# A change to a kernel

A Trainium2 kernel in raw Bass. Each change is traced through the code before it is run; then its result is given, and at the end why.

## The inputs

From the reference program:

~~~python
kernel_name = 'mk_metaformer_d1_conv_nchw256_r4_a75307'
~~~

The reference program's inputs, by name, type and shape:

~~~text
x: float32 [32, 64, 56, 56]
L0_conv_weight: float32 [64, 64, 3, 3]
L0_conv_gamma: float32 [64]
L0_conv_beta: float32 [64]
L0_ffn_Wr: float32 [64, 8]
L0_ffn_br: float32 [8]
L0_ffn_W1: float32 [8, 64, 64]
L0_ffn_b1: float32 [8, 64]
L0_ffn_g1: float32 [8, 64]
L0_ffn_be1: float32 [8, 64]
L0_ffn_m1: float32 [8, 64]
L0_ffn_v1: float32 [8, 64]
L0_ffn_W2: float32 [8, 64, 64]
L0_ffn_b2: float32 [8, 64]
L0_ffn_g2: float32 [8, 64]
L0_ffn_be2: float32 [8, 64]
L0_ffn_m2: float32 [8, 64]
L0_ffn_v2: float32 [8, 64]
L0_ffn_Wo: float32 [8, 64, 64]
L0_ffn_bo: float32 [8, 64]
~~~

## The kernel

This version passes the check below. Parts that the changes do not touch are left out, as marked.

~~~python
from contextlib import ExitStack
import concourse.bass as bass
from concourse import mybir
F32 = mybir.dt.float32
F32R = mybir.dt.float32r
F16 = mybir.dt.float16
BF16 = mybir.dt.bfloat16
I32 = mybir.dt.int32
ALU = mybir.AluOpType
ACT = mybir.ActivationFunctionType
AX = mybir.AxisListType
P = 128
B, C, H, W = 32, 64, 56, 56
# ... lines 14 to 24 stand in the diff
NG = BG * W
QUADS = E // 4
UNITS = G * QUADS
POINTS = 6
LN_EPS, BN1_EPS, BNF_EPS = 1e-5, 1e-5, 1e-3
EXP_MASK = 0x7F800000
SQRT2 = 2.0 ** 0.5
class Schedule:
    def __init__(self, t, x1, centre, power, var, root, square, inv, logits, gate, turn, wb):
# ... lines 34 to 59 stand in the diff
        wr = sb("wr", [P, E], F32)
        brb = sb("brb", [W, 2, E], F32)
        bias = sb("bias", [P, 2, PAIRS], F32)
        negb2 = sb("negb2", [P, PAIRS], F32)
        expert_const = sb("expert_const", [C, P], F32)
        gate_w = sb("gate_w", [C, C], F32)
        wT = sb("wT", [C, W], F32)
        bn = sb("bn", [P, 17], F32)
        SCALE, OFFSET, SW, OFFSET1 = bn[:, 0:1], bn[:, 1:2], bn[:, 2:3], bn[:, 16:17]
        gb = sb("gb", [P, 2], F32)
        fold = ExitStack()
        rows = sb("rows", [P, 4, E * C], F32, fold)
        cols = sb("cols", [P, 6, 2, PAIRS], F32, fold)
        wraw = sb("wraw", [P, E, C], F32, fold)
        w2raw = sb("w2raw", [P, PAIRS, C], F32, fold)
        c2sel = sb("c2sel", [P, PAIRS, 2, 2 * E], F32, fold)
        tmp = sb("tmp", [P, 2, E * C], F32, fold)
        fold.close()
# ... lines 78 to 91 stand in the diff
        o = sb("o", [P, B, W], F32)
        t = sb("t", [P, G, NG], F32)
        xc = sb("xc", [P, 2, STEPS, 2, NG], F32)
        spread = sb("spread", [P, STEPS, 2, NG], F32)
        rs = sb("rs", [P, NG], F32)
        sq = sb("sq", [P, NG], F32)
        vareps = sb("vareps", [P, NG], F32)
        upper = sb("upper", [P, NG], F32)
        placed = sb("placed", [C, PAIRS * 2, W], F32)
# ... lines 101 to 108 left out
        ps = ctx.enter_context(nc.psum_tensor("ps", [P, 8, 512], F32))
        L1_BANKS, L2_BANKS, ACC_BANKS = 0, (2, 4), 6
        s_cw = sem("s_cw")
        s_ffn = sem("s_ffn")
        s_w2 = sem("s_w2")
        s_const = sem("s_const")
        s_zero = sem("s_zero")
        s_dve = sem("s_dve")
        f_pool = sem("f_pool")
        f_act = sem("f_act")
        f_dve = sem("f_dve")
# ... lines 120 to 132 stand in the diff
        t_done = sem("t_done")
        x1_done = sem("x1_done")
        centre_done = sem("centre_done")
        xc_kept = sem("xc_kept")
        xc_done = sem("xc_done")
        var_done = sem("var_done")
        var_read = sem("var_read")
        root_steps = sem("root_steps")
        root_done = sem("root_done")
# ... lines 142 to 147 left out
        logits_done = sem("logits_done")
# ... lines 149 to 164 left out
        z2_full = [sem(f"z2_full{i}") for i in range(2)]
        v_done = [sem(f"v_done{i}") for i in range(2)]
        centre_free = sem("centre_free")
        logits_free = sem("logits_free")
        turn_free = sem("turn_free")
        wb_free = sem("wb_free")
        l1_free = sem("l1_free")
        l2_free = sem("l2_free")
        l3_free = sem("l3_free")
        l3_done = sem("l3_done")
        upper_done = sem("upper_done")
# ... lines 176 to 184 stand in the diff
        STEADY = Schedule(
            t=(12, 15, 18, 21), x1=(20, 24, 26, 32), centre=(31, 43), power=(33, 45),
            var=52, root=54, square=57, inv=(60, 62), logits=87, gate=90, turn=93, wb=95)
        AHEAD = Schedule(
            t=(0, 0, 0, 0), x1=(0, 0, 0, 0), centre=(1, 2), power=(1, 2),
            var=3, root=3, square=3, inv=(3, 3), logits=5, gate=5, turn=5, wb=5)
        def places_at(when, h):
            return [g for g in range(len(when)) if when[g] == h]
        def body_of_chunks(chunk):
            for k in range(RP):
                chunk(k, k % 2, k == 0, min(RP - 1 - k, 2))
        def prep_point(prep, k, s, left, half):
            if left:
                prep(STEADY, k + 1, 1 - s, half + HALVES)
            if left > 1:
                prep(STEADY, k + 2, s, half)
        def prep_ahead(prep):
            for h in range(AHEAD.logits):
                prep(AHEAD, 0, 0, h)
# ... lines 204 to 216 stand in the diff
                for s in stored:
                    sp.sem_inc(s, 16)
# ... lines 219 to 241 stand in the diff
                            sp.wait_ge(x_loaded[p], 32)
                        load_half(q, q, p)
                def spread_rs(q, s):
                    sp.wait_ge(rs_done, q + 1)
                    for i in range(2 * STEPS):
                        sp.dma_start(rs_rows[s, :, i // 2, i % 2], rs[32 * i:32 * i + 2, :]).then_inc(rs_kept, 16)
                    sp.wait_ge(rs_kept, 32 * STEPS * q + 32 * STEPS)
                    for p in range(STEPS):
                        for h in range(2):
                            sp.dma_start(spread[64 * h:64 * h + 64, p],
# ... lines 252 to 261 stand in the diff
                        sp.wait_ge(x1g_done, G * k + 2)
                        load_half(k + 2, s, 0)
                    if not first:
                        store(k - 1, G - 1)
                    if left > 1:
                        sp.wait_ge(x1g_done, G * k + G)
                        load_half(k + 2, s, 1)
                    if left:
                        spread_rs(k + 1, 1 - s)
                    for g in range(G - 1):
                        store(k, g)
                    if not left:
# ... lines 274 to 276 left out
                for s in stored:
                    sp.wait_ge(s, 32 * RP + 16)
            @block.gpsimd
            def _(pool):
                for s, n in (*((u, 1) for u in u_done), (feat_done, 1)):
                    pool.sem_inc(s, n)
                nc.gpsimd.memset(ident[:], 0.0).then_inc(s_const, 1)
                nc.gpsimd.memset(halves[:], 0.0).then_inc(s_const, 1)
                nc.gpsimd.memset(ones64[:], 0.0)
                nc.gpsimd.memset(var_ones[:], 0.0)
                pool.wait_ge(s_const, 2)
                nc.gpsimd.affine_select(out=ident[:], in_=ident[:], compare_op=ALU.not_equal, fill=1.0, base=0,
                                        pattern=[[-1, P]], channel_multiplier=1).then_inc(s_const, 1)
                for n, base in enumerate((0, C, -C)):
                    pool.wait_ge(s_const, 3 + n)
                    nc.gpsimd.affine_select(out=halves[:], in_=halves[:], compare_op=ALU.not_equal, fill=0.5, base=base,
                                            pattern=[[-1, P]], channel_multiplier=1).then_inc(s_const, 1)
                for h in range(2):
                    pool.wait_ge(s_const, 6 + h)
                    nc.gpsimd.memset(ones64[64 * h:64 * h + 64, 64 * h:64 * h + 64], 1.0 / C).then_inc(s_const, 1)
                for h in range(2):
# ... lines 298 to 303 stand in the diff
                    dma(cols[:, i, 0, :], vec.rearrange("(q two) h -> (two h) q", two=2), allow_slow_non_contiguous=True).then_inc(s_ffn, 16)
                for i, vec in enumerate((g2, v2, b2, m2, be2)):
                    for hi in range(2):
                        dma(cols[64 * hi:64 * hi + 64, i, 1, :], vec.rearrange("(t n) h -> t h n", t=2)[hi], allow_slow_non_contiguous=True).then_inc(s_ffn, 16)
                for hi in range(2):
                    dma(wraw[64 * hi:64 * hi + 64], W1.rearrange("e d h -> d e h")).then_inc(s_ffn, 16)
                    dma(wo[64 * hi:64 * hi + 64], Wo.rearrange("(t n) h c -> t h n c", t=2)[hi]).then_inc(s_ffn, 16)
                dma(gb[0:64, 1:2], beta.rearrange("(c o) -> c o", o=1)).then_inc(s_ffn, 16)
                dma(gb[64:128, 1:2], beta.rearrange("(c o) -> c o", o=1)).then_inc(s_ffn, 16)
                for hi in range(2):
                    dma(brb[:, hi, :], br.rearrange("(o e) -> o e", o=1).broadcast_to([W, E])).then_inc(s_ffn, 16)
                dma(w2raw[:], W2.rearrange("(q two) h k -> (two h) q k", two=2)).then_inc(s_w2, 16)
                pool.wait_ge(s_zero, 2)
                for hi in range(2):
                    dma(wr[64 * hi:64 * hi + 64, :], Wr).then_inc(s_ffn, 16)
                    dma(expert_const[E * hi:E * hi + E, 64 * hi:64 * hi + 64], bo).then_inc(s_w2, 16)
# ... lines 320 to 325 left out
                def inverse_root(var, first):
                    step(T.tensor_tensor(var, var, first, ALU.mult))
                    step(T.tensor_tensor(var, var, first, ALU.mult))
                    step(T.tensor_scalar(var, var, -0.5, 1.5, ALU.mult, ALU.add))
                    step(T.tensor_tensor(first, first, var, ALU.mult))
# ... lines 331 to 339 left out
                step(T.tensor_tensor(col(2), col(2), col(3), ALU.subtract))
                step(T.tensor_scalar(wr[:], wr[:], 1.0 / B, None, ALU.mult))
# ... lines 342 to 350 left out
                for n in range(PAIRS):
                    for hi in range(2):
                        half = slice(64 * hi, 64 * hi + 64)
                        e = PAIRS * hi + n
                        step(T.tensor_copy(c2sel[half, n].rearrange("p a e -> p (a e)")[:, e:e + 3 * E + 1:3 * E],
                                           bias[half, 1, n:n + 1].broadcast_to([C, 2])))
# ... lines 357 to 359 left out
                for hi in range(2):
                    half = slice(64 * hi, 64 * hi + 64)
                    step(T.tensor_tensor(w2[half], w2raw[half],
                                         row(2)[half].rearrange("p (q two k) -> p q two k", two=2, k=C)[:, :, hi, :], ALU.mult))
# ... lines 364 to 367 left out
                def feature(q, s):
                    for p in range(STEPS):
                        pool.wait_ge(u_done[p], q + 2)
                    pool.wait_ge(logits_done, q + 1)
                    nc.gpsimd.tensor_tensor(feat2[:], xc[:, s, 0], xc[:, s, 1], ALU.add).then_inc(p_feat, 1)
                    for n, half in enumerate((NG // 2, NG // 4)):
                        pool.wait_ge(p_feat, FEAT_STEPS * q + n + 1)
                        nc.gpsimd.tensor_tensor(feat2[:, :, 0:half], feat2[:, :, 0:half], feat2[:, :, half:2 * half], ALU.add).then_inc(p_feat, 1)
                    pool.wait_ge(p_feat, FEAT_STEPS * q + FEAT_STEPS)
                    nc.gpsimd.tensor_tensor(feat[:], feat2[:, :, 0:W], feat2[:, :, W:2 * W], ALU.add).then_inc(feat_done, 1)
                def add_const(k, s, g):
# ... lines 379 to 381 left out
                    images = slice(BG * g, BG * g + BG)
                    nc.gpsimd.tensor_tensor(o[:, images, :], xin[:, s, images, :], gconst[:, s:s + 1, :].broadcast_to([P, BG, W]),
                                            ALU.add).then_inc(x1g_done, 1)
                def add_upper(k, g):
                    pool.wait_ge(upper_done, G * k + g + 2)
# ... lines 387 to 389 left out
                def chunk(k, s, first, left):
                    for g in range(G - 1):
                        add_const(k, s, g)
                    if not first:
# ... lines 394 to 396 left out
                    if left:
                        for p in range(STEPS):
                            norm(k + 1, 1 - s, p)
                        feature(k + 1, 1 - s)
                    add_upper(k, 1)
                    add_upper(k, 2)
                    if not left:
                        add_upper(k, G - 1)
                for p in range(STEPS):
                    norm(0, 0, p)
                feature(0, 0)
# ... lines 408 to 449 stand in the diff
                    pe.wait_ge(u_done[g // 2], k + 2)
                    if i:
                        pe.wait_ge(h_done[0], unit + 1)
                    elif not (isinstance(k, int) and k == 0 and u == 0):
                        pe.wait_ge(h_done[1], unit)
                    pe.sem_inc(l1_free, 1)
                    for two in range(2):
                        for ab in range(2):
                            half = slice(64 * ab, 64 * ab + 64)
                            last = mm(ps[64 * two:64 * two + 64, L1_BANKS + ab, 0:NG], w1[half, P * q + C * two:P * q + C * two + C],
                                      xc[half, s, g // 2, ab ^ (g % 2), :], start=True, stop=True)
                    last.then_inc(z1_full[i], 1)
                def layer2(k, u, ab, first, left):
# ... lines 463 to 469 left out
                    if ab == 0 and u == 1 and left:
                        pe.wait_ge(var_read, k + 2)
                    if ab == 0 and u == UNITS - 1 and left:
                        pe.wait_ge(logits_read, k + 2)
                    if ab == 1 and left > 1 and u in (5, 7):
                        pe.wait_ge(xc_kept, STEPS * k + 2 * STEPS + (1 if u == 5 else 2))
                    pe.sem_inc(l2_free, 1)
                    for low, i in ((0, 0), (1, 1), (0, 1), (1, 0)):
                        rows_ = slice(64 * low, 64 * low + 64)
                        last = mm(ps[64 * i:64 * i + 64, L2_BANKS[ab] + low, 0:NG], w2[rows_, Q + QUADS * i, :],
                                  h[rows_, u % 2, i, ab, :], start=True, stop=True)
                    last.then_inc(z2_full[ab], 1)
                def layer3(k, u, d):
                    unit, g, Q = UNITS * k + u, u // QUADS, u % QUADS
                    if d == 0:
                        for ab in range(2):
                            pe.wait_ge(v_done[ab], unit + 2)
                        if Q == 0:
                            pe.wait_ge(out_done, G * k + g + 1)
                            pe.wait_ge(upper_done, G * k + g + 1)
                        pe.sem_inc(l3_free, 1)
                    for low, par in ((0, 0), (1, 1), (0, 1), (1, 0)):
                        rows_ = slice(64 * low, 64 * low + 64)
                        last = mm(ps[64 * par:64 * par + 64, ACC_BANKS + low, 0:NG], wo[rows_, 2 * Q + d, :],
                                  v[rows_, u % 2, par ^ (g % 2), d, :], start=(Q == 0 and d == 0), stop=(Q == QUADS - 1 and d == 1))
                    if d:
                        last.then_inc(l3_done, 1)
                def prep(at, q, s, h):
                    Y, Z = L2_BANKS
                    for p in places_at(at.centre, h):
                        pe.wait_ge(x1_done, G * q + 2 * p + 2 + G)
                        if at is AHEAD or isinstance(q, int) and q == 1:
# ... lines 502 to 505 left out
                        pe.sem_inc(centre_free, 1)
                        for low, high in ((0, 0), (1, 1), (0, 1), (1, 0)):
                            rows_ = slice(64 * low, 64 * low + 64)
                            g = 2 * p + (low ^ high)
                            last = mm(ps[64 * high:64 * high + 64, Z + low, 0:NG], centre64[rows_, :],
                                      xin[rows_, s, BG * g:BG * g + BG, :], start=True, stop=True)
                        last.then_inc(centre_done, 1)
                    if h == at.var:
                        pe.wait_ge(xc_done, STEPS * q + STEPS)
                        if at is STEADY:
                            pe.wait_ge(v_done[0], UNITS * (q - 1) + 2)
                        for i in range(2 * STEPS):
                            last = mm(ps[32 * i:32 * i + 32, Y, 0:NG], var_ones[:], spread[:, i // 2, i % 2, :], start=True, stop=True)
                        last.then_inc(var_done, 1)
                    if h == at.logits:
                        pe.wait_ge(feat_done, q + 2)
                        if at is STEADY:
# ... lines 523 to 525 left out
                        pe.sem_inc(logits_free, 1)
                        for par in range(2):
                            for low in range(2):
                                rows_ = slice(64 * low, 64 * low + 64)
                                last = mm(ps[0:W, Y + low, E * par:E * par + E], feat[rows_, par, :], wr[rows_, :], start=True, stop=True)
                        last.then_inc(logits_done, 1)
                    if h == at.turn:
                        pe.wait_ge(gate_done, q + 1)
                        if at is STEADY:
                            pe.wait_ge(v_done[0], UNITS * (q - 1) + UNITS - 1 + 2)
                        pe.sem_inc(turn_free, 1)
                        mm(ps[0:C, Y, 0:W], gate_w[:], ident[0:C, 0:W], start=True, stop=True).then_inc(wT_full, 1)
                    if h == at.wb:
                        pe.wait_ge(placed_done, q + 1)
                        pe.wait_ge(wT_done, q + 1)
                        pe.sem_inc(wb_free, 1)
                        for hi in range(2):
                            last = mm(ps[64 * hi:64 * hi + 64, Y + 1, 0:NG], to_half[:, hi, :], placed[:].rearrange("p a w -> p (a w)"),
                                      start=True, stop=True)
                        last.then_inc(wb_full, 1)
                        for par in range(2):
                            last = mm(ps[64 * par:64 * par + 64, Y, 0:W], expert_const[:, 64 * par:64 * par + 64], wT[:], start=True, stop=True)
                        last.then_inc(g_full, 1)
                def chunk(k, s, first, left):
                    for u in range(UNITS):
                        following = (k, s, u + 1) if u + 1 < UNITS else (k + 1, 1 - s, 0)
                        before = (k, u - 1) if u else (k - 1, UNITS - 1)
                        some_follows = left or u + 1 < UNITS
                        some_before = u or not first
                        if some_follows:
                            layer1(*following, 0)
                        prep_point(prep, k, s, left, POINTS * u)
                        layer2(k, u, 0, first, left)
                        prep_point(prep, k, s, left, POINTS * u + 1)
                        if some_before:
                            layer3(*before, 0)
                        prep_point(prep, k, s, left, POINTS * u + 2)
                        if some_follows:
                            layer1(*following, 1)
                        prep_point(prep, k, s, left, POINTS * u + 3)
                        layer2(k, u, 1, first, left)
                        prep_point(prep, k, s, left, POINTS * u + 4)
                        if some_before:
                            layer3(*before, 1)
                        prep_point(prep, k, s, left, POINTS * u + 5)
                    if not left:
# ... lines 572 to 575 left out
                for a in range(2):
                    for n in range(PAIRS):
                        last = mm(ps[0:2 * E, ACC_BANKS, C * a:C * a + C], c2sel[:, n, a, :], wo[:, n, :], start=(n == 0), stop=(n == PAIRS - 1))
                last.then_inc(s_pe, 1)
                for i in range(2):
                    layer1(0, 0, 0, i)
                prep_early(prep, 0, HALVES)
                pe.wait_ge(f_dve, 1)
                prep(AHEAD, 0, 0, AHEAD.logits)
# ... lines 585 to 619 stand in the diff
                    for var, first in ((rows[:, 1, :], tmp[:, 0, :]), (cols[:, 1], cols[:, 5]), (rows[:, 3, :], tmp[:, 1, :])):
                        A(first, var, ACT.Ln).then_inc(f_act, 1)
# ... lines 622 to 630 stand in the diff
                    unit, q = UNITS * k + u, u % QUADS + QUADS * i
                    act.wait_ge(z1_full[i], unit + 1)
                    if not (isinstance(k, int) and k == 0 and u == 0):
                        act.wait_ge(z2_full[1], unit)
                    A(h[:, u % 2, i], ps[:, L1_BANKS:L1_BANKS + 2, 0:NG], ACT.Relu, bias=bias[:, 0, q:q + 1]).then_inc(h_done[i], 1)
                def take_upper(k, g):
                    act.wait_ge(l3_done, UNITS * k + QUADS * g + QUADS + RING2)
                    if not (isinstance(k, int) and k == 0 and g == 0):
                        act.wait_ge(sum_done, G * k + g)
                    A(upper[:], ps[:, ACC_BANKS + 1, 0:NG], ACT.Copy).then_inc(upper_done, 1)
                def prep(at, q, s, h):
                    Y, Z = L2_BANKS
                    if h == at.gate:
                        act.wait_ge(gate_sub, q + 1)
                        A(gate_e[:], gate[:], ACT.Exp).then_inc(gate_exp, 1)
                    for p in places_at(at.centre, h):
                        act.wait_ge(centre_done, STEPS * q + p + 1)
                        A(xc[:, s, p], ps[:, Z:Z + 2, 0:NG], ACT.Copy).then_inc(xc_kept, 1)
                    for p in places_at(at.power, h):
                        act.wait_ge(xc_kept, STEPS * q + p + 1)
                        act.wait_ge(u_done[p], q + 1)
                        A(spread[:, p], xc[:, s, p], ACT.Square).then_inc(xc_done, 1)
                    for g in places_at(at.t, h):
                        act.wait_ge(x1_done, G * q + g + 1)
                        yq = y[:, q, BG * g:BG * g + BG, :] if isinstance(q, int) else \
                            y[:, bass.ds(q, 1), BG * g:BG * g + BG, :].rearrange("p o b w -> p (o b) w")
                        A(t[:, g].rearrange("p (b w) -> p b w", w=W), yq, ACT.Relu, bias=OFFSET1, scale=SCALE).then_inc(t_done, 1)
                    if h == at.var:
                        act.wait_ge(var_done, q + 1)
                        A(rs[:], ps[:, Y, 0:NG], ACT.Ln, bias=LN_EPS).then_inc(root_steps, 1)
                        A(vareps[:], ps[:, Y, 0:NG], ACT.Copy, bias=LN_EPS).then_inc(var_read, 1)
                    if h == at.root:
                        act.wait_ge(root_steps, 2 * q + 1)
                        A(rs[:], rs[:], ACT.Exp, scale=-0.5).then_inc(root_steps, 1)
                    if h == at.square:
                        act.wait_ge(root_steps, 2 * q + 2)
                        A(sq[:], rs[:], ACT.Square).then_inc(root_done, 1)
                    if h == at.turn:
                        act.wait_ge(wT_full, q + 1)
                        act.wait_ge(placed_done, q + 1)
                        A(wT[0:2 * E, :], ps[0:2 * E, Y, 0:W], ACT.Copy).then_inc(wT_done, 1)
                    if h == at.wb:
                        act.wait_ge(wb_full, q + 1)
                        A(wb[:, s].rearrange("p a b w -> p (a b w)"), ps[:, Y + 1, 0:NG], ACT.Copy).then_inc(wb_done, 1)
                        act.wait_ge(g_full, q + 1)
                        A(gconst[:, s, :], ps[:, Y, 0:W], ACT.Copy, bias=-1.0).then_inc(g_done, 1)
                def chunk(k, s, first, left):
                    for u in range(UNITS):
                        following = (k, u + 1) if u + 1 < UNITS else (k + 1, 0)
                        if u == 1 and not first:
# ... lines 681 to 683 left out
                        for i in range(2):
                            if left or u + 1 < UNITS:
                                layer1_out(*following, i)
                            for p in range(POINTS // 2):
                                prep_point(prep, k, s, left, POINTS * u + POINTS // 2 * i + p)
                    if not left:
# ... lines 690 to 692 left out
                prep_early(prep, 0, STEADY.centre[0])
                for i in range(2):
                    layer1_out(0, 0, i)
                prep_early(prep, STEADY.centre[0], HALVES)
                prep(AHEAD, 0, 0, AHEAD.logits)
                body_of_chunks(chunk)
            @block.vector
            def _(dve):
# ... lines 701 to 714 stand in the diff
                    ins.then_inc(s_dve, 1)
                    dve.wait_ge(s_dve, count[0])
                dve.wait_ge(s_cw, 16 * N_CW)
                dve.wait_ge(s_zero, 2)
                cflat = cwt[:].rearrange("p a b c -> p (a b c)")
                step(V.tensor_reduce(bn[:, 3:4], cflat, AX.X, ALU.add))
                step(V.tensor_scalar(bn[:, 3:4], bn[:, 3:4], 1.0 / (C * TAPS), None, ALU.mult))
                step(V.tensor_scalar(cflat, cflat, bn[:, 3:4], None, ALU.subtract))
                step(V.tensor_tensor(cwa[:], cflat, cflat, ALU.mult))
                step(V.tensor_reduce(bn[:, 7:8], cwa[:], AX.X, ALU.add))
                dve.wait_ge(s_const, 8)
                step(V.tensor_copy(identb[:], ident[0:64, 0:64]))
                places = ident[0:C, 0:2 * E].rearrange("p (a h n) -> p a h n", a=2, h=2)
                step(V.tensor_reduce(to_half4[:].rearrange("p a h -> p (a h)"), ident[0:C, 0:2 * E].rearrange("p (r n) -> p r n", n=PAIRS), AX.X, ALU.add))
                step(V.tensor_tensor(to_half4[:, 0, :], to_half4[:, 0, :], to_half4[:, 1, :], ALU.add))
                for hi in range(2):
                    V.tensor_copy(to_half[:, hi, :], to_half4[:, 0, hi:hi + 1].broadcast_to([C, C]))
# ... lines 732 to 779 stand in the diff
                V.tensor_scalar(bn[:, 13:14], ps[:, 0, 1:2], SW, None, ALU.mult).then_inc(d_bn, 1)
                dve.wait_ge(d_bn, 1)
                V.tensor_scalar(bn[:, 10:11], var, SW, BN1_EPS, ALU.mult, ALU.add).then_inc(a_stats, 1)
                dve.wait_ge(s_act, 4)
                V.reciprocal(bn[:, 15:16], bn[:, 11:12]).then_inc(d_bn, 1)
                dve.wait_ge(d_bn, 2)
                V.tensor_scalar(bn[:, 14:15], bn[:, 15:16], SW, None, ALU.mult).then_inc(d_bn, 1)
                dve.wait_ge(d_bn, 3)
# ... lines 788 to 791 left out
                V.tensor_tensor(OFFSET, gb[:, 1:2], bn[:, 14:15], ALU.subtract).then_inc(d_bn, 1)
                dve.wait_ge(d_bn, 6)
                V.tensor_scalar(OFFSET1, OFFSET, 1.0, None, ALU.add).then_inc(s_bn, 1)
                def layer2_out(k, s, u, ab):
# ... lines 796 to 798 left out
                    dve.wait_ge(z2_full[ab], unit + 2)
                    if ab == 0:
                        dve.wait_ge(l3_done, unit + 1)
                    par = ab ^ (g % 2)
                    for d in range(2):
                        n = 2 * Q + d
                        last = V.scalar_tensor_tensor(out=v[:, u % 2, ab, d, :].rearrange("p (b w) -> p b w", w=W),
                                                      in0=ps[:, L2_BANKS[ab] + d, 0:NG].rearrange("p (b w) -> p b w", w=W), scalar=negb2[:, n:n + 1],
                                                      in1=wb[:, s, n, par:par + 1, :].broadcast_to([P, BG, W]),
                                                      op0=ALU.max, op1=ALU.mult)
                    last.then_inc(v_done[ab], 1)
                def add_out(k, g):
                    dve.wait_ge(l3_done, UNITS * k + QUADS * g + QUADS + RING2)
                    dve.wait_ge(x1g_done, G * k + g + 1)
                    og = o[:, BG * g:BG * g + BG, :].rearrange("p b w -> p (b w)")
                    V.tensor_tensor(og, ps[:, ACC_BANKS, 0:NG], og, ALU.add).then_inc(out_done, 1)
                GATE_STEPS, RS_STEPS = 4, 2
                def prep(at, q, s, h):
                    Y, Z = L2_BANKS
                    for g in places_at(at.x1, h):
                        if g % 2 == 0:
                            dve.wait_ge(x_loaded[g // 2], 32 * q + 32)
                        dve.wait_ge(t_done, G * q + g + 1)
                        xg = xin[:, s, BG * g:BG * g + BG, :]
                        V.scalar_tensor_tensor(out=xg, in0=t[:, g].rearrange("p (b w) -> p b w", w=W), scalar=2.0, in1=xg,
                                               op0=ALU.min, op1=ALU.add).then_inc(x1_done, 1)
                    if h == at.inv[0]:
# ... lines 826 to 828 left out
                    if h == at.inv[1]:
# ... lines 830 to 833 left out
                    if h == at.logits:
                        dve.wait_ge(logits_done, q + 2)
                        lower, higher = (ps[0:W, Y + i, 0:2 * E] for i in range(2))
# ... lines 837 to 840 left out
                    if h == at.gate:
# ... lines 842 to 844 left out
                        V.tensor_tensor(gate[:], gate[:], gate_s[:, :, 0:1].broadcast_to([W, 2, E]), ALU.subtract).then_inc(gate_sub, 1)
# ... lines 846 to 852 left out
                    if h == at.turn:
                        dve.wait_ge(wT_full, q + 1)
                        V.tensor_tensor(placed[:], ps[0:C, Y:Y + 1, 0:W].broadcast_to([C, 2 * PAIRS, W]),
                                        own_place[:].rearrange("p n a -> p (n a)").rearrange("p (j o) -> p j o", o=1).broadcast_to([C, 2 * PAIRS, W]),
                                        ALU.mult).then_inc(placed_done, 1)
                def chunk(k, s, first, left):
                    for u in range(UNITS):
                        if u == 1 and not first:
# ... lines 861 to 863 left out
                        prep_point(prep, k, s, left, POINTS * u)
                        layer2_out(k, s, u, 0)
                        for p in range(1, POINTS - 1):
                            prep_point(prep, k, s, left, POINTS * u + p)
                        layer2_out(k, s, u, 1)
                    if not left:
# ... lines 870 to 873 left out
                V.tensor_tensor(expert_const[0:2 * E, :], expert_const[0:2 * E, :], ps[0:2 * E, ACC_BANKS, 0:P], ALU.add).then_inc(f_dve, 1)
# ... lines 875 to 879 left out
def kernel(**inputs):
# ... lines 881 to 889 left out
    args.append(nc.dram_tensor("out", (B, C, H, W), F32, kind="ExternalOutput").ap())
# ... lines 891 to 893 left out
~~~

## The check

Each version is built for the chip and then run in the instruction-level simulator with its race detector on. The run must end, and the outputs must be finite and agree with the reference within bounds. A version can fail by a data race, a semaphore race, a deadlock, NaN or inf, wrong values, a read of memory that it has not written, or a refusal by the build. The simulator fills memory that was never written with NaN and refuses most reads of bytes that still belong to an earlier tile.

## Change 1, to the kernel above

~~~diff
--- before.py
+++ after.py
@@ -14,11 +14,15 @@
 E = 8
 PAIRS = E // 2
 RP = H // 2
-SLOTS = RP + 1
-TAPS = 9
+KERNEL = 3
+TAPS = KERNEL * KERNEL
 GA = 4
 KG = RP // GA
-XRING = 4
+NA = KG * W
+TWOS = B // 2
+XRING = 3
+SRING = 2
+TILES = ((0, 0), (1, 1), (0, 1), (1, 0))
 STEPS = 2
 G = 4
 BG = B // G
@@ -34,26 +38,22 @@
         self.t, self.x1, self.centre, self.power = t, x1, centre, power
         self.var, self.root, self.square, self.inv = var, root, square, inv
         self.logits, self.gate, self.turn, self.wb = logits, gate, turn, wb
-def slot_group(i):
-    return (0 if i == 0 else KG * i + 1), KG * (i + 1) + 1
 def metaformer_kernel(nc, x, cw, gamma, beta, Wr, br, W1, b1, g1, be1, m1, v1, W2, b2, g2, be2, m2, v2, Wo, bo, out):
     with ExitStack() as ctx:
         def sb(name, shape, dt, to=ctx):
             return to.enter_context(nc.sbuf_tensor(name, shape, dt))
         def sem(name):
             return ctx.enter_context(nc.semaphore(name))
-        XIN_OVER = -(-2 * B // SLOTS)
         y = sb("y", [P, RP, B, W], F16)
         ident = sb("ident", [P, P], F32)
         ones64 = sb("ones64", [P, P], F32)
-        centre = sb("centre", [P, P], F32R)
         var_ones = sb("var_ones", [P, 32], F32)
         centre64 = sb("centre64", [P, C], F32)
         to_half = sb("to_half", [C, 2, C], F32)
         to_half4 = sb("to_half4", [C, 2, 2], F32)
         own_place = sb("own_place", [C, PAIRS, 2], F32)
         halves = sb("halves", [P, P], F32)
-        convw = sb("convw", [P, 3, 2, P], BF16)
+        convw = sb("convw", [P, TAPS, C], BF16)
         w1 = sb("w1", [P, E * C], F32)
         w2 = sb("w2", [P, PAIRS, C], F32)
         wo = sb("wo", [P, PAIRS, C], F32)
@@ -78,14 +78,12 @@
         h = sb("h", [P, 2, 2, 2, NG], F32)
         v = sb("v", [P, 2, 2, 2, NG], F32)
         early = ExitStack()
-        xa = sb("xa", [P, XRING, SLOTS, W], F32, early)
-        xhi = sb("xhi", [P, 2, SLOTS, W], F32R, early)
-        xlo = sb("xlo", [P, 2, SLOTS, W], F32R, early)
-        sgn = sb("sgn", [P, 2, SLOTS, W + 2], BF16, early)
+        xa = sb("xa", [P, XRING, 2, GA, NA], F32, early)
+        sgn = sb("sgn", [P, SRING, H + 2, W + 2], BF16, early)
         stats = sb("stats", [P, B, GA, 6], F32, early)
         cwt = sb("cwt", [P, C, 3, 3], F32, early)
         cwa = sb("cwa", [P, C * TAPS], F32, early)
-        cwsign = sb("cwsign", [C, 3, 5, C], BF16, early)
+        cwsign = sb("cwsign", [C, KERNEL, KERNEL, C], BF16, early)
         identb = sb("identb", [C, C], BF16, early)
         early.close()
         xin = sb("xin", [P, 2, B, W], F32)
@@ -120,13 +118,13 @@
         s_act = sem("s_act")
         s_pe = sem("s_pe")
         s_xa = [sem(f"s_xa{i}") for i in range(XRING)]
-        a_hi = sem("a_hi")
-        a_split = sem("a_split")
         a_centred = sem("a_centred")
         a_signed = sem("a_signed")
         a_conv = sem("a_conv")
         a_kept = sem("a_kept")
         a_stats = sem("a_stats")
+        a_free = sem("a_free")
+        s_centre = sem("s_centre")
         d_bn = sem("d_bn")
         s_bn = sem("s_bn")
         x_loaded = [sem(f"x_loaded{p}") for p in range(STEPS)]
@@ -176,9 +174,12 @@
         out_done = sem("out_done")
         sum_done = sem("sum_done")
         stored = [sem(f"stored{g}") for g in range(G)]
-        RING2, RINGA, RINGS = 2, GA, 2 * GA
-        x_pairs = x.rearrange("b c (k two) w -> b c k two w", two=2)
+        RING2 = 2
+        A_BANKS, CONV_BANKS = (0, 2), (4, 6)
         N_CW, N_W2, N_FFN = 4, 3, 29
+        def xa_slot(m):
+            return (m + XRING - 1) % XRING
+        N_XA = 64
         FOLD_VAR = 3
         FOLD_ALL = 34
         HALVES = POINTS * UNITS
@@ -204,13 +205,6 @@
         def prep_early(prep, first, end):
             for h in range(first, end):
                 prep(STEADY, 1, 1, h)
-        def body_of_images(eng, image, between=lambda: None):
-            with eng.Fori(0, B // XRING - 1) as r:
-                for i in range(XRING):
-                    image(XRING * r + i, i, r, 0)
-            between()
-            for i in range(XRING):
-                image(B - XRING + i, i, B // XRING - 1, XRING - 1 - i)
         with nc.Block() as block:
             @block.sync
             def _(sp):
@@ -219,23 +213,20 @@
                 for h in range(2):
                     sp.dma_start(cwt[64 * h:64 * h + 64], cw).then_inc(s_cw, 16)
                     sp.dma_start(gb[64 * h:64 * h + 64, 0:1], gamma.rearrange("(c o) -> c o", o=1)).then_inc(s_cw, 16)
-                def load_image(b, slot):
-                    xb = x_pairs[b] if isinstance(b, int) else x_pairs[bass.ds(b, 1)].rearrange("o c k t w -> (o c) k t w")
-                    sp.dma_start(xa[0:64, slot, 1:SLOTS, :], xb[:, :, 1, :]).then_inc(s_xa[slot], 16)
-                    sp.dma_start(xa[64:128, slot, 0:RP, :], xb[:, :, 0, :]).then_inc(s_xa[slot], 16)
-                sp.wait_ge(s_zero, 1)
-                for b in range(XRING):
-                    load_image(b, b)
-                with sp.Fori(0, B // XRING - 1) as r:
-                    for i in range(XRING):
-                        sp.wait_ge(a_split, XRING * r + i + 1)
-                        load_image(XRING * r + XRING + i, i)
+                def load_images(m):
+                    if m >= XRING:
+                        sp.wait_ge(a_centred, GA * (m - XRING) + GA)
+                    for n in range(2):
+                        for h in range(2):
+                            xb = x[2 * m + (n ^ h), :, RP * h:RP * h + RP, :].rearrange("c k w -> c (k w)")
+                            sp.dma_start(xa[64 * h:64 * h + 64, xa_slot(m), n].rearrange("p g e -> p (g e)"), xb).then_inc(s_xa[xa_slot(m)], 16)
+                for m in range(TWOS):
+                    load_images(m)
                 def load_half(q, s, p):
                     images = slice(2 * BG * p, 2 * BG * p + 2 * BG)
-                    xq = x[images, :, bass.ds(2 * q, 2), :] if not isinstance(q, int) else x[images, :, 2 * q:2 * q + 2, :]
                     for h in range(2):
-                        sp.dma_start(xin[64 * h:64 * h + 64, s, images], xq[:, :, h, :].rearrange("b c w -> c b w")).then_inc(x_loaded[p], 16)
-                sp.wait_ge(a_split, B - XRING + XIN_OVER)
+                        sp.dma_start(xin[64 * h:64 * h + 64, s, images], x[images, :, RP * h + q, :].rearrange("b c w -> c b w")).then_inc(x_loaded[p], 16)
+                sp.wait_ge(a_centred, GA * (TWOS - 1))
                 for q in range(2):
                     for p in range(STEPS):
                         if q:
@@ -252,10 +243,9 @@
                                          rs_rows[s, h, p:p + 1].broadcast_to([C, 2, NG])).then_inc(rb_loaded[p], 16)
                 def store(k, g):
                     images = slice(BG * g, BG * g + BG)
-                    oq = out[images, :, bass.ds(2 * k, 2), :] if not isinstance(k, int) else out[images, :, 2 * k:2 * k + 2, :]
                     sp.wait_ge(sum_done, G * k + g + 1)
                     for h in range(2):
-                        sp.dma_start(oq[:, :, h, :].rearrange("b c w -> c b w"),
+                        sp.dma_start(out[images, :, RP * h + k, :].rearrange("b c w -> c b w"),
                                      o[64 * h:64 * h + 64, images]).then_inc(stored[g], 16)
                 def chunk(k, s, first, left):
                     if left > 1:
@@ -298,6 +288,7 @@
                     pool.wait_ge(s_const, 8 + h)
                     nc.gpsimd.memset(var_ones[64 * h:64 * h + 64, h:h + 3:2], 1.0 / C).then_inc(s_const, 1)
                 dma = pool.dma_start
+                pool.wait_ge(s_xa[xa_slot(0)], N_XA)
                 for i, vec in enumerate((g1, v1, g2, v2)):
                     dma(rows[:, i, :], vec.rearrange("(o e) h -> o (e h)", o=1).broadcast_to([P, E * C])).then_inc(s_ffn, 16)
                 for i, vec in enumerate((g1, v1, b1, m1, be1)):
@@ -408,42 +399,49 @@
                 body_of_chunks(chunk)
             @block.tensor
             def _(pe):
-                for s, n in ((a_conv, RINGS), (z2_full[0], 1), (z2_full[1], 1), (l3_done, RING2), (logits_done, 1)):
+                for s, n in ((z2_full[0], 1), (z2_full[1], 1), (l3_done, RING2), (logits_done, 1)):
                     pe.sem_inc(s, n)
                 mm = nc.tensor.matmul
                 pe.wait_ge(s_act, 2)
-                for kx in range(3):
-                    for n, first in enumerate((1, 0, 3, 2)):
-                        at = ps[:, kx // 2, 256 * (kx % 2) + 64 * n:256 * (kx % 2) + 64 * n + 64]
-                        last = mm(at, cwsign[:, kx, first:first + 2, :].rearrange("p a c -> p (a c)"), identb[:], start=True, stop=True)
+                for tap in range(TAPS):
+                    for hi in range(2):
+                        last = mm(ps[64 * hi:64 * hi + 64, tap // 8, C * (tap % 8):C * (tap % 8) + C], cwsign[:, tap // KERNEL, tap % KERNEL, :], identb[:],
+                                  start=True, stop=True)
                 last.then_inc(s_pe, 1)
-                def centre_image(b, i):
-                    pe.wait_ge(a_split, b + 1)
+                def centre_images(m, g):
+                    if g == 0:
+                        pe.wait_ge(s_xa[xa_slot(m)], N_XA * (m // XRING) + N_XA)
+                    pe.wait_ge(a_signed, GA * m + g + 1)
+                    pe.sem_inc(a_free, 1)
+                    for low, high in TILES:
+                        rows_ = slice(64 * low, 64 * low + 64)
+                        last = mm(ps[64 * high:64 * high + 64, A_BANKS[g % 2] + low, 0:NA], centre64[rows_, :],
+                                  xa[rows_, xa_slot(m), low ^ high, g, :], start=True, stop=True)
+                    last.then_inc(a_centred, 1)
+                def conv_images(m, g):
+                    if g == 0:
+                        pe.wait_ge(a_signed, GA * m + GA + 2)
+                    pe.wait_ge(a_kept, GA * m + g + 1)
+                    pe.sem_inc(a_free, 1)
+                    for tap in range(TAPS):
+                        ky, kx = tap // KERNEL, tap % KERNEL
+                        for low, high in TILES:
+                            rows_ = slice(64 * low, 64 * low + 64)
+                            top = RP * high + KG * g + ky
+                            last = mm(ps[64 * high:64 * high + 64, CONV_BANKS[g % 2] + low, 0:NA], convw[rows_, tap, :],
+                                      sgn[rows_, m % SRING, top:top + KG, kx:kx + W], start=(tap == 0), stop=(tap == TAPS - 1))
+                    last.then_inc(a_conv, 1)
+                pe.wait_ge(s_centre, 1)
+                for g in range(GA):
+                    centre_images(0, g)
+                pe.wait_ge(s_act, 3)
+                for m in range(TWOS):
                     for g in range(GA):
-                        lo, hi = slot_group(g)
-                        pe.wait_ge(a_signed, GA * b + g + 1)
-                        at = ps[:, g, 0:(hi - lo) * W]
-                        mm(at, centre[:], xhi[:, i % 2, lo:hi, :], start=True, stop=False)
-                        mm(at, centre[:], xlo[:, i % 2, lo:hi, :], start=False, stop=True).then_inc(a_centred, 1)
-                def conv_image(b, i):
-                    for g in range(GA):
-                        pe.wait_ge(a_signed, GA * b + g + 1 + RINGA)
-                        pe.wait_ge(a_kept, GA * b + g + 1)
-                        at = ps[:, GA + g, 0:KG * W]
-                        for kx in range(3):
-                            for nxt in range(2):
-                                last = mm(at, convw[:, kx, nxt, :], sgn[:, i % 2, KG * g + nxt:KG * g + nxt + KG, kx:kx + W],
-                                          start=(kx + nxt == 0), stop=(kx + nxt == 3))
-                        last.then_inc(a_conv, 1)
-                pe.wait_ge(s_act, 3)
-                centre_image(0, 0)
-                def image(b, i, r, left):
-                    if not isinstance(b, int) or left:
-                        centre_image(b + 1, i + 1)
-                    conv_image(b, i)
-                body_of_images(pe, image)
+                        if m + 1 < TWOS:
+                            centre_images(m + 1, g)
+                        conv_images(m, g)
                 for n in range(2):
-                    pe.wait_ge(a_stats, B + 1 + 3 * n)
+                    pe.wait_ge(a_stats, TWOS + 1 + 3 * n)
                     mm(ps[:, 0, n:n + 1], halves[:], bn[:, 4 + n:5 + n], start=True, stop=True).then_inc(s_pe, 1)
                 def layer1(k, s, u, i):
                     unit, g, q = UNITS * k + u, u // QUADS, u % QUADS + QUADS * i
@@ -585,35 +583,27 @@
                 body_of_chunks(chunk)
             @block.scalar
             def _(act):
-                for s, n in ((a_signed, RINGA), (a_kept, RINGA), (upper_done, 1)):
+                for s, n in ((a_signed, 2), (a_kept, 2), (upper_done, 1)):
                     act.sem_inc(s, n)
                 A = nc.scalar.activation
                 act.wait_ge(s_dve, 6)
                 A(bn[:, 8:9], bn[:, 7:8], ACT.Sqrt, scale=1.0 / (C * TAPS - 1)).then_inc(s_act, 1)
-                A(cwsign[:, :, 1:4, :], cwt[0:64].rearrange("p ci ky kx -> p kx ky ci"), ACT.Sign).then_inc(s_act, 1)
+                A(cwsign[:], cwt[0:64].rearrange("p ci ky kx -> p ky kx ci"), ACT.Sign).then_inc(s_act, 1)
                 act.preload_act_table_set("natural_log_exp_and_others")
                 act.wait_ge(s_pe, 1)
-                A(convw[:, 0:2].rearrange("p k a m -> p (k a m)"), ps[:, 0, :], ACT.Copy)
-                A(convw[:, 2].rearrange("p a m -> p (a m)"), ps[:, 1, 0:256], ACT.Copy).then_inc(s_act, 1)
-                def sign_image(b, i):
-                    act.wait_ge(a_conv, GA * b + GA)
-                    for g in range(GA):
-                        lo, hi = slot_group(g)
-                        act.wait_ge(a_centred, GA * b + g + 1)
-                        A(sgn[:, i % 2, lo:hi, 1:W + 1], ps[:, g, 0:(hi - lo) * W].rearrange("p (k w) -> p k w", w=W),
-                          ACT.Sign).then_inc(a_signed, 1)
-                def keep_image(b):
-                    for g in range(GA):
-                        act.wait_ge(a_conv, GA * b + g + 1 + RINGS)
-                        yb = y[:, KG * g:KG * g + KG, b, :] if isinstance(b, int) else \
-                            y[:, KG * g:KG * g + KG, bass.ds(b, 1), :].rearrange("p k o w -> p (k o) w")
-                        A(yb, ps[:, GA + g, 0:KG * W].rearrange("p (k w) -> p k w", w=W), ACT.Copy).then_inc(a_kept, 1)
-                act.wait_ge(s_zero, 2)
-                sign_image(0, 0)
-                def image(b, i, r, left):
-                    if not isinstance(b, int) or left:
-                        sign_image(b + 1, i + 1)
-                    keep_image(b)
+                A(convw[:, 0:8].rearrange("p t c -> p (t c)"), ps[:, 0, :], ACT.Copy)
+                A(convw[:, 8], ps[:, 1, 0:C], ACT.Copy).then_inc(s_act, 1)
+                def sign_images(m, g):
+                    if g == 0 and m >= SRING:
+                        act.wait_ge(a_conv, GA * (m - SRING) + GA)
+                    act.wait_ge(a_centred, GA * m + g + 1)
+                    rows_ = sgn[:, m % SRING, 1:H + 1, 1:W + 1].rearrange("p (two k) w -> p two k w", two=2)
+                    A(rows_[:, :, KG * g:KG * g + KG, :], ps[:, A_BANKS[g % 2]:A_BANKS[g % 2] + 2, 0:NA].rearrange("p a (k w) -> p a k w", w=W),
+                      ACT.Sign).then_inc(a_signed, 1)
+                def keep_images(m, g):
+                    act.wait_ge(a_conv, GA * m + g + 1)
+                    A(y[:, KG * g:KG * g + KG, 2 * m:2 * m + 2, :].rearrange("p k b w -> p b k w"),
+                      ps[:, CONV_BANKS[g % 2]:CONV_BANKS[g % 2] + 2, 0:NA].rearrange("p b (k w) -> p b k w", w=W), ACT.Copy).then_inc(a_kept, 1)
                 def fold_roots():
                     act.wait_ge(f_pool, FOLD_VAR)
                     count = 0
@@ -622,9 +612,18 @@
                         act.wait_ge(f_act, count + 1)
                         A(first, first, ACT.Exp, scale=-0.5).then_inc(f_act, 1)
                         count += 2
-                body_of_images(act, image, fold_roots)
+                act.wait_ge(s_zero, 2)
+                for g in range(GA):
+                    sign_images(0, g)
+                for m in range(TWOS):
+                    for g in range(GA):
+                        if m + 1 < TWOS:
+                            sign_images(m + 1, g)
+                        keep_images(m, g)
+                    if m == TWOS // 2:
+                        fold_roots()
                 act.preload_act_table_set("sqrt_and_others")
-                act.wait_ge(a_stats, B + 5)
+                act.wait_ge(a_stats, TWOS + 5)
                 A(bn[:, 11:12], bn[:, 10:11], ACT.Sqrt).then_inc(s_act, 1)
                 act.preload_act_table_set("natural_log_exp_and_others")
                 def layer1_out(k, u, i):
@@ -701,14 +700,11 @@
                 V = nc.vector
                 for s, n in ((v_done[0], 1), (v_done[1], 1), (out_done, 1), (x1_done, G)):
                     dve.sem_inc(s, n)
-                V.memset(xa[:, :, 0:1, :], 0.0)
-                V.memset(xa[:, :, RP:SLOTS, :], 0.0).then_inc(s_zero, 1)
                 V.memset(sgn[:], 0.0)
                 V.memset(gate_w[:], 0.0)
                 V.memset(wT[:], 0.0)
                 V.memset(expert_const[:], 0.0)
-                V.memset(c2sel[:], 0.0)
-                V.memset(cwsign[:], 0.0).then_inc(s_zero, 1)
+                V.memset(c2sel[:], 0.0).then_inc(s_zero, 2)
                 count = [0]
                 def step(ins):
                     count[0] += 1
@@ -732,48 +728,31 @@
                 V.tensor_tensor(own_place[:].rearrange("p n a -> p a n"), places[:, :, 0, :], places[:, :, 1, :], ALU.add)
                 for hi in range(2):
                     half = slice(64 * hi, 64 * hi + 64)
-                    V.tensor_tensor(centre64[half, :], ident[half, half], ones64[half, half], ALU.subtract)
-                V.tensor_tensor(centre[:], ident[:], ones64[:], ALU.subtract)
-                def split(b, i, r):
-                    s4 = i % XRING
-                    dve.wait_ge(s_xa[s4], 32 * (r + i // XRING) + 32)
-                    if not (isinstance(b, int) and b < 2):
-                        dve.wait_ge(a_centred, GA * b - GA)
-                    V.tensor_copy(xhi[:, i % 2], xa[:, s4]).then_inc(a_hi, 1)
-                    dve.wait_ge(a_hi, b + 1)
-                    V.tensor_tensor(xlo[:, i % 2], xa[:, s4], xhi[:, i % 2].bitcast(F32), ALU.subtract).then_inc(a_split, 1)
-                def image_stats(b):
-                    for g in range(GA):
-                        dve.wait_ge(a_kept, GA * b + g + 1 + RINGA)
-                        k = slice(KG * g, KG * g + KG)
-                        if isinstance(b, int):
-                            yb, sb_ = y[:, k, b, :], stats[:, b, g, :]
-                        else:
-                            yb = y[:, k, bass.ds(b, 1), :].rearrange("p k o w -> p (k o) w")
-                            sb_ = stats[:, bass.ds(b, 1), g, :].rearrange("p o s -> p (o s)")
-                        last = V.bn_stats(sb_, yb)
-                    last.then_inc(a_stats, 1)
-                split(0, 0, 0)
-                split(1, 1, 0)
+                    last = V.tensor_tensor(centre64[half, :], ident[half, half], ones64[half, half], ALU.subtract)
+                last.then_inc(s_centre, 1)
+                def image_stats(m, g):
+                    dve.wait_ge(a_kept, GA * m + g + 3)
+                    for b in range(2 * m, 2 * m + 2):
+                        last = V.bn_stats(stats[:, b, g, :], y[:, KG * g:KG * g + KG, b, :])
+                    if g == GA - 1:
+                        last.then_inc(a_stats, 1)
                 step(V.scalar_tensor_tensor(out=cwa[:], in0=cflat, scalar=-1.0, in1=cflat, op0=ALU.mult, op1=ALU.max))
                 step(V.tensor_reduce(bn[:, 9:10], cwa[:], AX.X, ALU.add))
                 dve.wait_ge(s_act, 1)
                 step(V.reciprocal(SW, bn[:, 8:9]))
                 step(V.tensor_scalar(bn[:, 9:10], bn[:, 9:10], SW, SQRT2 / (C * TAPS), ALU.mult, ALU.mult))
                 step(V.tensor_scalar(SW.bitcast(I32), bn[:, 9:10].bitcast(I32), EXP_MASK, None, ALU.bitwise_and))
-                def image(b, i, r, left):
-                    if not isinstance(b, int) or left >= 2:
-                        split(b + 2, i + 2, r)
-                    image_stats(b)
-                body_of_images(dve, image)
+                for m in range(TWOS):
+                    for g in range(GA):
+                        image_stats(m, g)
                 mean, var = bn[:, 12:13], bn[:, 13:14]
-                dve.wait_ge(a_stats, B)
+                dve.wait_ge(a_stats, TWOS)
                 V.bn_aggr(bn[:, 4:6], stats[:].rearrange("p b g s -> p (b g s)")).then_inc(a_stats, 1)
                 dve.wait_ge(s_pe, 2)
                 V.tensor_copy(mean, ps[:, 0, 0:1]).then_inc(a_stats, 1)
-                dve.wait_ge(a_stats, B + 2)
+                dve.wait_ge(a_stats, TWOS + 2)
                 V.tensor_tensor(bn[:, 14:15], bn[:, 4:5], mean, ALU.subtract).then_inc(a_stats, 1)
-                dve.wait_ge(a_stats, B + 3)
+                dve.wait_ge(a_stats, TWOS + 3)
                 V.scalar_tensor_tensor(out=bn[:, 5:6], in0=bn[:, 14:15], scalar=bn[:, 14:15], in1=bn[:, 5:6],
                                        op0=ALU.mult, op1=ALU.add).then_inc(a_stats, 1)
                 dve.wait_ge(s_pe, 3)
~~~

### Trace

**1. The hunks, in order.**
- Constants: `NA = 392`, `TWOS = 16`, `XRING = 3`, `SRING = 2`, `TILES`. `SLOTS` and `slot_group` go.
- SBUF: `centre` goes. `convw` is [P, 9, 64]. `early` holds the new `xa` and `sgn`, a smaller `cwsign`, and no `xhi`/`xlo`.
- Semaphores: `a_hi` and `a_split` go. `a_free` and `s_centre` come.
- `A_BANKS = (0, 2)`, `CONV_BANKS = (4, 6)`, `xa_slot`, `N_XA = 64`. `body_of_images` goes.
- SP: `load_images`, row selection `RP * h + q`, and the wait before `xin`.
- Pool: a wait on `s_xa` before its DMAs.
- PE: tap transposes into banks 0 and 1, `centre_images`, `conv_images`, and the place of the `s_act` wait.
- ACT: new `cwsign` and `convw` copies, `sign_images`, `keep_images`, placement of `fold_roots`.
- DVE: memsets, `s_centre`, image statistics, counts based on `TWOS`.

**2. Space and aliasing.** The new `early` is 37632 (`xa`) + 13456 (`sgn`) + 3072 + 2304 + 2304 + 1152 + 128 = 60048 bytes per partition. The old one was 68424, and persistent buffers shrink too, so space closes. `xin` is 14336 bytes at the same base as `xa`, whose slots are 12544 each, so it covers slot 0 and the head of slot 1. Does a late image still occupy them? `xa_slot` gives m=0→2, 1→0, 2→1, 13→0, 14→1, 15→2. `sp.wait_ge(a_centred, GA * (TWOS - 1))` waits for 60, meaning m=0 to 14 are centred. Image pair 15 is in slot 2, so this wait closes it.

**3. Loads.** Each pair issues four DMAs, 64 increments. PE waits for `N_XA * (m // XRING) + N_XA`: m=0 needs 64 on slot 2, m=3 needs 128, m=15 needs 384 after six loads. Reloading at m=3 needs `a_centred >= 4`, which PE reaches only after consuming the first 64. Two loads never share an unfinished count. Pool's wait for 64 on slot 2 is met by m=0 alone. Each source is 28*56 = 1568 elements and each destination 4*392 = 1568.

**4. Data mapping.** In centring, partition half `low` holds image half `low`, index `low ^ high` selects image `high`, and the output is image `high` on partitions 64*high in bank A+low. `sign_images` puts bank index into the `two` dimension of the rows, which matches. In convolution, rows of image `low` go out as half `high` in bank CONV+low. `keep_images` writes that bank index to image `2m + b`, with the spatial half on partitions. The largest `top` is 28+21+2 = 51, and 51+7 = 58, the height of `sgn`. Loads of `xin` and stores use `RP * h + q`, matching `y`. This closes.

**5. PE tiles.** Could different row tiles write one bank, which the Trainium skill's PSUM page warns against? In both functions the bank is base+low and the row tile is low, so each bank has one row tile. The four accumulations use different bank and partition-half pairs, so `start` at tap 0 clears no sibling's bits. This closes.

**6. Weights.** `cwsign[:]` is now written whole, so its removed memset is not needed. Transposing with `identb` gives [ci, co] per tap; taps 0 to 7 fill bank 0 and tap 8 uses bank 1 columns 0 to 63. `convw[:, 0:8]` is 512 elements. The removed `xa` memset is also unneeded because every slot is fully loaded. The single memset increment `then_inc(s_zero, 2)` gives the total 2 that all waits ask for. The skill's overview says compute semaphores go by 1, so an increment of 2 is a small uncertainty at build time.

**7. Steady ring counts.** `a_signed` starts at 2. With t = 4m+g, centring waits for t+1, so t-1 signs are complete, including t-2, the previous user of that bank pair. For t=5 that means four signs. Convolution at m=0 waits for 6, four signs. `a_kept` works likewise. `sign_images(2, 0)` waits for `a_conv >= 4`, freeing `sgn` slot 0. At m=15 convolution waits for 66, which is 64 signs plus 2. PE can run `centre_images(1,0)` and `conv_images(0,0)` before ACT reaches `keep_images(0,0)`, so there is no cycle. Statistics wait for t+3, meaning t+1 keeps. These counts close.

**8. First trip of centring.** What protects banks 0 and 1, which still carry transposed weights? PE finishes the taps with `last.then_inc(s_pe, 1)`. ACT then runs `act.wait_ge(s_pe, 1)`, reads `ps[:, 0, :]` and `ps[:, 1, 0:C]`, and only the second read performs the third `s_act` increment. PE does this:

`pe.wait_ge(s_centre, 1)`
`for g in range(GA): centre_images(0, g)`
`pe.wait_ge(s_act, 3)`

For g=0 the output is `ps[..., A_BANKS[0] + low, 0:NA]`, banks 0 and 1, columns 0 to 391, all partitions. The wait that covers the weight reads stands after these writes.

**9. Can another wait order them?** `a_signed >= 1` is met by `act.sem_inc` of 2 at ACT's start, before its copies. `s_xa[2] >= 64` comes from SP's loads, which wait for nothing on ACT at m=0. `s_centre` comes from DVE after `s_cw`, `s_zero`, `s_const` and its own `s_dve` steps; DVE's first printed wait on `s_act` comes afterwards and asks only for 1. `pe.sem_inc(a_free, 1)` waits for nothing. PE's earlier `s_act >= 2` covers ACT only up to the sign of the weights. In the old order `pe.wait_ge(s_act, 3)` preceded `centre_image(0, 0)`. So PE writes and ACT reads the same bytes of banks 0 and 1 with no ordering edge. The PSUM page also makes a simultaneous PE write and ACT read of one bank and quadrant a collision. A late image load may separate them in time, but creates no dependency on ACT's reads. Group 1 uses banks 2 and 3 and is clean; group 2 needs a real sign, which follows ACT's copies.

**10. Remaining places.** The mean matmul into bank 0 waits for `a_stats >= 17`, after all keeps and, through ACT's FIFO, all signs. DVE's `TWOS + 2` and `TWOS + 3` and ACT's `TWOS + 5` preserve the old offsets. `fold_roots` at m=8 adds no printed cycle.

**11. Weighing.** The fault met first is `centre_images(0, 0)` overwriting banks 0 and 1 against ACT's `convw` copies. It lacks an ordering edge on every schedule, so the race detector should report it before values are compared. The increment of 2 ranks well below. The forecast is a data race.

Verdict before the run: it fails with a data race (chance of passing: 6 in 100).

### Result

The version failed with a data race.

~~~text
PsumBankConflict: PSUM bank conflict (core 0): PE WRITE(ps) and the earlier PE WRITE(ps) both use PSUM bank 1, partitions 64-95, and nothing orders them: the earlier instruction is PE instruction #18 and engine PE is only synchronized with PE instructions through #0. PSUM collision: two Tensor Engine matmuls from different row tiles (stationary operands at SBUF partitions 0 and 64, tiling mode 64x64) write the same PSUM bank quadrant (partitions 64-127 and 64-127) without ordering. The PE array runs different row tiles of one tiling mode concurrently; on trn2 this is NRT error 1004 (PSUM_COLLISION) at 4 or more fp32 columns per matmul and silently wrong sums at 1-2 columns.
Prior Instruction I-2067 :  PE Matmult out=[dt.float32@ps_set+262656:[[4096, 64], [1, 64]]] in=[dt.bfloat16@identb_set:[[64, 64], [1, 64]], dt.bfloat16@cwsign_set+512:[[576, 64], [1, 64]]] start_tensor_calc=True stop_tensor_calc=True tile_size=(64, 64) tile_position=(0, 64)  update:S[s_pe]++1
Current Instruction I-2073 :  PE Matmult out=[dt.float32@ps_set+262656:[[4096, 64], [1, 392]]] in=[dt.float32@xa_set+608384:[[9408, 64], [1, 392]], dt.float32@centre64_set+4096:[[64, 64], [1, 64]]] start_tensor_calc=True stop_tensor_calc=True tile_size=(64, 64) tile_position=(64, 64) 
~~~

## Trying a fix

Steps 8 and 9 name the missing wait. The message gives its PE side: I-2067, tap 8's transpose from partition 0, and I-2073, `centre_images(0, 0)` from partition 64, both write bank 1. `s_act` at 3 follows ACT's `s_pe` wait, so it orders both the transposes and the copies.

~~~diff
--- before.py
+++ after.py
@@ -432,8 +432,8 @@
                                       sgn[rows_, m % SRING, top:top + KG, kx:kx + W], start=(tap == 0), stop=(tap == TAPS - 1))
                     last.then_inc(a_conv, 1)
+                pe.wait_ge(s_act, 3)
                 pe.wait_ge(s_centre, 1)
                 for g in range(GA):
                     centre_images(0, g)
-                pe.wait_ge(s_act, 3)
                 for m in range(TWOS):
                     for g in range(GA):
~~~

ACT's third `s_act` increment needs only `s_dve`, `s_pe` and its two copies, none of which needs centring, so the earlier wait makes no cycle. It covers every transpose and both weight reads. Later centring and convolution keep one row tile per bank, and the `xin` loads stay clear of slot 2. What remains is a fault hidden so far, in the left-out waits around `fold_roots` or in the values. A pass is likely. Chance of passing: 84 in 100.

The patched version passed the check.

The run confirms that the earlier `s_act` wait gives the order that was missing and that no second fault shows in the simulator; the patched version was not run on a chip. This cures the fault and keeps every other line of the change. It gives up the overlap of pair 0's first centring groups with the transposes and with ACT's `convw` copies. The forecast's doubt about left-out waits around `fold_roots` did not come true.

## Why change 1 failed

The deciding rule is in the message and in the Trainium skill's PSUM page: different row tiles may not access one bank at the same time. Before the change, `pe.wait_ge(s_act, 3)` stood ahead of `centre_image(0, 0)` and protected banks 0 and 1, since ACT raises `s_act` to 3 only after `act.wait_ge(s_pe, 1)`.

A chip is exposed too: if the matmuls overlap, the page gives error 1004 at 4 or more columns, and here there are 64 and 392.

The trace in hindsight. The forecast of a data race was right, but its named pair was not the reported one. Steps 8 and 9 decided it by finding the displaced `s_act` wait. Their pair, PE's write against ACT's copies, was also unordered, and no run reported it separately.

Step 11 is false in "The fault met first is `centre_images(0, 0)` overwriting banks 0 and 1 against ACT's `convw` copies": the message reports two PE matmuls.

Step 5 is false in "each bank has one row tile": bank 1 also takes tap 8 from row tile 0. The step compared only the two new functions.

The doubt over `then_inc(s_zero, 2)` is settled for build and simulator, since the patched version keeps it.

To carry over. When a wait on PE is moved behind new row-tiled matmuls, compare their row tile, bank and quadrant with the PE writes before them, setup transposes included, and their bank and quadrant with pending reads and writes by other engines.
